# A change to a kernel

A Trainium2 kernel in raw Bass. Each change is traced through the code before it is run; then its result is given, and at the end why.

## The inputs

The reference program's inputs, by name, type and shape:

~~~text
x: float32 [64, 64, 256]
ctx_2048: float32 [64, 128, 256]
L0_xattn_Wq: float32 [256, 256]
L0_xattn_bq: float32 [256]
L0_xattn_Wkv: float32 [256, 512]
L0_xattn_bkv: float32 [512]
L0_xattn_Wp: float32 [256, 256]
L0_xattn_bp: float32 [256]
L0_attn_Wq: float32 [256, 256]
L0_attn_Wk: float32 [256, 64]
L0_attn_Wv: float32 [256, 64]
L0_attn_Wout: float32 [256, 256]
L0_ffn_gate_w: float32 [8, 256]
L0_ffn_shared_wg: float32 [352, 256]
L0_ffn_shared_wu: float32 [352, 256]
L0_ffn_shared_wd: float32 [256, 352]
L0_ffn_exp_wg: float32 [8, 176, 256]
L0_ffn_exp_wu: float32 [8, 176, 256]
L0_ffn_exp_wd: float32 [8, 256, 176]
~~~

## The kernel

This version passes the check below. Parts that the changes do not touch are left out, as marked.

~~~python
from contextlib import ExitStack
import numpy as np
import concourse.bass as bass
from concourse import mybir
# ... lines 5 to 11 stand in the diff
AX = mybir.AxisListType
P = 128
D = 256
DC = D // P
H = 16
HD = D // H
BANK = 512
ROUND = 12582912.0
# ... lines 20 to 26 stand in the diff
    QT, KT = NT // P, NK // P
    UNITS = H * QT
    CH = 2 * BANK
    NCH = NK // CH
    PARTS = 3
    KR = PARTS * HD
    CG = 4
    TG = 4
    NG = QT // TG
    x_t = a["x"].rearrange("b t d -> (b t) d").rearrange("(n p) d -> p n d", p=P)
    out_t = out.rearrange("b t d -> (b t) d").rearrange("(n p) d -> p n d", p=P)
    kT_d = nc.dram_tensor("keys_transposed", [H * KR, NK], BF16, kind="Internal").ap()
    qT_d = nc.dram_tensor("queries_transposed", [D, NT], BF16, kind="Internal").ap()
    v_d = nc.dram_tensor("value_integers", [H, P, KT * HD], F16, kind="Internal").ap()
    att_d = nc.dram_tensor("attention_outputs", [NG, P, TG, D], F32, kind="Internal").ap()
    top = ExitStack()
    with top:
        def sb(name, shape, dt, ctx=top):
            return ctx.enter_context(nc.sbuf_tensor(name, shape, dt))
# ... lines 46 to 52 left out
        def sem(name, ctx=top):
            return ctx.enter_context(nc.semaphore(name))
# ... lines 55 to 65 left out
        q_step = sb("q_step", [P, UNITS + 2], F32, mid)
# ... lines 67 to 71 left out
        v_f = sb("v_f", [P, KT, D], F32, pre)
# ... lines 73 to 76 left out
        with nc.Block() as block:
            @block.sync
            def _(sp):
                sp.dma_start(x_all[:], x_t).then_inc(s_x, 16)
                for dst, src in ((wkv_sb, a["L0_xattn_Wkv"]), (wq_sb, a["L0_xattn_Wq"]), (wp_sb, a["L0_xattn_Wp"])):
                    sp.dma_start(dst[:], src.rearrange("(c p) n -> p c n", p=P)).then_inc(s_w, 16)
# ... lines 83 to 117 left out
                        nc.vector.reciprocal(rstd[:], std[:])
                    @block.scalar
                    def _(act):
                        act.wait_ge(s_st, 2)
                        nc.scalar.activation(std[:], mean_var[:, :, 1], ACT.Sqrt, bias=eps[:]).then_inc(s_sd, 1)
        layer_norm("query")
        G = 2
        NI = KT // G
        cs = ExitStack()
        cT = [sb(f"cT{i}", [P, DC, G * P], F32, cs) for i in range(2)]
        b_low = sb("b_low", [P, 2 * D], F32, cs)
        b_mid = sb("b_mid", [P, 2 * D], BF16, cs)
        b_parts = sb("b_parts", [P, 2 * D], BF16, cs)
        ones_h = sb("ones_h", [P, P], BF16, cs)
        k_f = [sb(f"k_f{i}", [P, G, D], F32, cs) for i in range(2)]
        k_amax = sb("k_amax", [P, G, H], F32, cs)
        k_st = sb("k_st", [P, G, H], F32, cs)
        k_rst = sb("k_rst", [P, G, H], F32, cs)
        k_a = sb("k_a", [P, G, D], F32, cs)
# ... lines 137 to 143 stand in the diff
        s_bp = sem("bias_parts", cs)
        s_kv = sem("kv_ready", cs)
        s_kc = sem("keys_copied", cs)
        s_vc = sem("values_copied", cs)
        s_kch = sem("key_steps", cs)
        s_kp = sem("key_parts_ready", cs)
        s_ktp = sem("keys_transposed", cs)
        s_kts = sem("keys_transposed_copied", cs)
        s_kst = [sem(f"keys_stored{i}", cs) for i in range(2)]
        START = 2
        def after(it):
            return it + START + 1
        def heads(ap):
            return ap.rearrange("p g (h d) -> p (g h) d", d=HD)
        def spread(ap):
            return ap.rearrange("p g h -> p (g h)").unsqueeze(2).to_broadcast([P, G * H, HD])
        with nc.Block() as block:
            cT_d = a["ctx_T"].rearrange("(c p) n -> p c n", p=P)
            @block.sync
            def _(sp):
                def load(it, i):
                    sp.dma_start(cT[i][:], cT_d[:, :, bass.ds(it * G * P, G * P)]).then_inc(s_c[i], 16)
                load(0, 0)
                load(1, 1)
                with sp.Fori(0, NI // 2 - 1) as k:
                    for i in range(2):
                        it = k * 2 + i
                        sp.wait_ge(s_kv, after(it))
                        load(it + 2, i)
            @block.gpsimd
            def _(pool):
                with pool.Fori(0, NI // 2) as k:
                    for i in range(2):
# ... lines 177 to 183 stand in the diff
            def _(pe):
                pe.sem_inc(s_kv, START)
                pe.sem_inc(s_ktp, START)
                def project(it, k, i):
                    pe.wait_ge(s_c[i], 16 * (k + 1))
                    pe.wait_ge(s_kc, after(it - 2))
                    pe.wait_ge(s_vc, after(it - 2))
                    for g in range(G):
                        nc.tensor.matmul(pKV[i][:, g, :], ones_h[:], b_parts[:], start=True, stop=False)
                        for c in range(DC):
                            mm = nc.tensor.matmul(pKV[i][:, g, :], cT[i][:, c, g * P:(g + 1) * P], wkv_sb[:, c, :],
                                                  start=False, stop=c == DC - 1)
                    mm.then_inc(s_kv, 1)
                def turn(it, i):
                    pe.wait_ge(s_kp, after(it))
                    pe.wait_ge(s_kts, after(it - 2))
                    for g in range(G):
                        flat = k_parts[i][:, g].rearrange("p h r d -> p (h r d)")
                        for c in range(KC):
# ... lines 203 to 207 left out
                project(1, 0, 1)
                with pe.Fori(0, NI // 2 - 1) as k:
                    for i in range(2):
                        turn(k * 2 + i, i)
                        project(k * 2 + i + 2, k + 1, i)
                turn(NI - 2, 0)
                turn(NI - 1, 1)
            @block.scalar
            def _(act):
                act.sem_inc(s_kc, START)
                act.sem_inc(s_vc, START)
                act.sem_inc(s_kts, START)
                def copies(it, i):
                    act.wait_ge(s_kv, after(it))
                    act.wait_ge(s_kp, after(it - 2))
                    nc.scalar.copy(k_f[i][:], pKV[i][:, :, 0:D]).then_inc(s_kc, 1)
                    nc.scalar.copy(v_f[:, bass.ds(it * G, G), :], pKV[i][:, :, D:2 * D]).then_inc(s_vc, 1)
                def evacuate(it, i, stores):
# ... lines 226 to 232 stand in the diff
                for i in range(2):
                    evacuate(i, i, None)
                    copies(i + 2, i)
                with act.Fori(1, NI // 2 - 1) as k:
                    for i in range(2):
                        evacuate(k * 2 + i, i, k)
                        copies(k * 2 + i + 2, i)
                evacuate(NI - 2, 0, NI // 2 - 1)
                evacuate(NI - 1, 1, NI // 2 - 1)
            @block.vector
            def _(dve):
                dve.sem_inc(s_kp, START)
                Q = 32
                nc.vector.memset(ones_h[:], 1.0).then_inc(s_bp, 1)
                nc.vector.memset(b_parts[:], 0.0).then_inc(s_bp, 1)
                nc.vector.tensor_copy(b_mid[:], bkv_sb[:]).then_inc(s_bp, 1)
                dve.wait_ge(s_bp, 3)
                nc.vector.tensor_copy(b_parts[0:Q, :], b_mid[0:Q, :]).then_inc(s_bp, 1)
# ... lines 251 to 257 left out
                def quantise(it, i):
# ... lines 259 to 267 left out
                    link(nc.vector.tensor_scalar(k_st[:], k_amax[:], 1.0 / 127.0, EPS_STEP, ALU.mult, ALU.max))
                    link(nc.vector.reciprocal(k_rst[:], k_st[:]))
                    link(nc.vector.tensor_tensor(heads(k_a[:]), k, spread(k_rst[:]), ALU.mult))
                    link(nc.vector.tensor_scalar(k_b[:], k_a[:], ROUND, ROUND, ALU.add, ALU.subtract))
                    link(nc.vector.tensor_tensor(heads(k_a[:]), heads(k_b[:]), spread(k_st[:]), ALU.mult))
# ... lines 273 to 281 left out
        cs.close()
        NI_Q = QT // G
        qs = ExitStack()
        xn = sb("xn", [P, G, D], F32, qs)
        xT = sb("xT", [P, G, DC, P], F32, qs)
        q_f = sb("q_f", [P, G, D], F32, qs)
        q_amax = sb("q_amax", [P, G, H], F32, qs)
        q_st = sb("q_st", [P, G, H], F32, qs)
        q_rst = sb("q_rst", [P, G, H], F32, qs)
        q_a = sb("q_a", [P, G, D], F32, qs)
        q_int = sb("q_int", [P, G, D], BF16, qs)
        qT_s = sb("qT_s", [P, DC, G, P], BF16, qs)
        pX = ps("pX", [P, G, DC, P], F32, qs)
        pQ = ps("pQ", [P, G, D], F32, qs)
        pQT = ps("pQT", [P, G, DC, P], BF16, qs)
# ... lines 297 to 306 left out
        with nc.Block() as block:
            @block.gpsimd
            def _(pool):
                for it in range(NI_Q):
                    if it > 0:
                        pool.wait_ge(s_xt, it + 1)
                    for g in range(G):
                        t = it * G + g
                        last = nc.gpsimd.tensor_scalar(xn[:, g, :], x_all[:, t, :], mean_var[:, t, 0:1],
                                                       rstd[:, t:t + 1], ALU.subtract, ALU.mult)
                        last.then_inc(s_xn, 1)
            @block.tensor
            def _(pe):
                for s in (s_xt, s_q, s_qtp):
                    pe.sem_inc(s, 1)
                def project(it):
                    pe.wait_ge(s_xn, G * (it + 1))
                    pe.wait_ge(s_xc, it + 1)
                    for g in range(G):
# ... lines 326 to 330 left out
                    for g in range(G):
# ... lines 332 to 336 left out
                def turn(it):
                    pe.wait_ge(s_qi, it + 2)
                    pe.wait_ge(s_qts, it + 1)
                    for g in range(G):
# ... lines 341 to 349 left out
            def _(act):
                for s in (s_xc, s_qc, s_qts):
                    act.sem_inc(s, 1)
                def copies(it):
                    act.wait_ge(s_xt, it + 2)
                    act.wait_ge(s_q, it + 1)
                    nc.scalar.copy(xT[:].rearrange("p g c n -> p (g c n)"),
# ... lines 357 to 359 left out
                    nc.scalar.mul(q_f[:], pQ[:], 1.0 / float(np.sqrt(HD))).then_inc(s_qc, 1)
                def evacuate(it):
                    act.wait_ge(s_qtp, it + 2)
                    act.wait_ge(s_qst, 16 * it)
                    nc.scalar.copy(qT_s[:].rearrange("p c g n -> p g c n"), pQT[:]).then_inc(s_qts, 1)
# ... lines 365 to 372 left out
            def _(dve):
                dve.sem_inc(s_qi, 1)
                with dve.Fori(0, NI_Q) as it:
# ... lines 376 to 383 left out
                    link(nc.vector.tensor_scalar(q_st[:], q_amax[:], 1.0 / 127.0, EPS_STEP, ALU.mult, ALU.max))
                    link(nc.vector.tensor_scalar(q_step[:, 0:UNITS].rearrange("p (h t) -> p t h", h=H)
                                                 [:, bass.ds(it * G, G), :], q_st[:], -1.0, None, ALU.mult))
                    link(nc.vector.reciprocal(q_rst[:], q_st[:]))
                    link(nc.vector.tensor_tensor(heads(q_a[:]), heads(q_f[:]), spread(q_rst[:]), ALU.mult))
# ... lines 389 to 391 left out
            def _(sp):
                with sp.Fori(0, NI_Q) as it:
                    sp.wait_ge(s_qts, it + 2)
                    sp.dma_start(qT_d.rearrange("(c p) n -> p c n", p=P)[:, :, bass.ds(it * G * P, G * P)],
# ... lines 396 to 399 left out
        k_op = [k_area[:, i * NK:(i + 1) * NK] for i in range(2)]
# ... lines 401 to 406 left out
        v_int = sb("v_int", [P, H, KT, HD], F16, vs)
        pV = ps("pV", [P, DC, P], F32, vs)
        pVB = ps("pVB", [P, D], F32, vs)
        s_v = sem("value_steps", vs)
# ... lines 411 to 415 left out
        with nc.Block() as block:
# ... lines 417 to 421 left out
            def _(dve):
                nc.vector.tensor_reduce(v_amax[:], v_f[:].rearrange("p t c -> p c t"), AX.X, ALU.max,
                                        apply_absolute_value=True).then_inc(s_v, 1)
                dve.wait_ge(s_vp, 1)
                nc.vector.tensor_reduce(v_col[:], pV[:], AX.X, ALU.max).then_inc(s_v, 1)
                dve.wait_ge(s_v, 2)
                nc.vector.tensor_scalar(v_step[:], v_col[:], 1.0 / 127.0, EPS_STEP, ALU.mult,
                                        ALU.max).then_inc(s_v, 1)
                dve.wait_ge(s_v, 3)
                for c in range(DC):
                    nc.vector.tensor_scalar(v_diag[:, c, :], ident[:], v_step[:, c:c + 1], None,
                                            ALU.mult).then_inc(s_v, 1)
                    nc.vector.tensor_scalar(wps_sb[:, c, :], wp_sb[:, c, :], v_step[:, c:c + 1], None, ALU.mult)
                dve.wait_ge(s_vp, 2)
                nc.vector.reciprocal(v_rst[:], pVB[:]).then_inc(s_v, 1)
                dve.wait_ge(s_v, 6)
                for b in range(KT // VB):
                    part = v_f[:, b * VB:(b + 1) * VB, :]
                    nc.vector.tensor_tensor(part, part, v_rst[:].unsqueeze(1).to_broadcast([P, VB, D]),
                                            ALU.mult).then_inc(s_vi, 1)
# ... lines 442 to 446 left out
            def _(sp):
                sp.wait_ge(s_vr, KT // VB)
                sp.dma_start(v_d.rearrange("h p n -> p h n"), v_int[:].rearrange("p h k d -> p h (k d)")
                             ).then_inc(s_vd, 16)
                sp.wait_ge(s_vd, 16)
            @block.tensor
            def _(pe):
                pe.wait_ge(s_v, 1)
                for c in range(DC):
                    mm = nc.tensor.transpose(pV[:, c, :], v_amax[:, c * P:(c + 1) * P], ident[:])
                mm.then_inc(s_vp, 1)
                pe.wait_ge(s_v, 5)
                for c in range(DC):
                    mm = nc.tensor.matmul(pVB[:, c * P:(c + 1) * P], ones[:], v_diag[:, c, :], start=True, stop=True)
                mm.then_inc(s_vp, 1)
        vs.close()
        pre.close()
        WIDTH = ((4, 3, 4, 3, 2), (3, 4, 3, 4, 2))
        NM = len(WIDTH[0])
        RING = 2
# ... lines 467 to 476 stand in the diff
        v_st = [sb(f"v_st{i}", [P, KT * HD], F16, xs) for i in range(2)]
# ... lines 478 to 484 stand in the diff
        bias = [sb(f"bias{i}", [P, 1], F32, xs) for i in range(2)]
        e_sum = [sb(f"e_sum{i}", [P, TG, NE], F32, xs) for i in range(2)]
        den = sb("den", [P, TG], F32, xs)
        rden = sb("rden", [P, TG], F32, xs)
        oT = sb("oT", [P, TG, P], F32, xs)
        fold = sb("fold", [P, HD], F32, xs)
        att_g = sb("att_g", [P, TG, D], F32, xs)
        ring = [ps(f"ring{i}", [P, (4 - i) * BANK], F32, xs) for i in range(RING)]
        pO = ps("pO", [P, TG, P], F32, xs)
        s_k = [sem(f"head_keys_loaded{i}", xs) for i in range(2)]
        s_qh = [sem(f"head_queries_loaded{i}", xs) for i in range(2)]
        s_v = [sem(f"head_values_loaded{i}", xs) for i in range(2)]
        s_init = sem("values_padded", xs)
        s_pad = sem("queries_padded", xs)
        s_fold = sem("fold_ready", xs)
        s_st = sem("head_steps_staged", xs)
        s_vo = sem("head_values_staged", xs)
        s_m = sem("scores_ready", xs)
        s_mu = sem("scores_copied", xs)
# ... lines 504 to 509 stand in the diff
        s_den = sem("denominators_ready", xs)
        s_rd = sem("reciprocals_ready", xs)
        s_fin = sem("head_finished", xs)
        s_as = sem("group_stored", xs)
        s_go = sem("transfer_may_begin", xs)
        s_turn = sem("values_may_be_staged", xs)
        def scored(u, j):
            return u * NM + j + 1
        def exped(u, j):
            return u * NE + j + 1
        def ge(e, s, value):
            if not isinstance(value, int) or value > 0:
                e.wait_ge(s, value)
        def slot(u, j):
            return ring[(u * NM + j) % RING]
        def span(par, j):
            at = sum(WIDTH[par][:j]) * BANK
            return at, WIDTH[par][j]
        def to_come(hp, t, ahead):
            return (hp, t + ahead) if t + ahead < TG else (1 - hp, t + ahead - TG)
        def exists(u):
            return not isinstance(u, int) or 0 <= u < UNITS
        with nc.Block() as block:
            @block.sync
            def _(sp):
                def turn(u, t):
                    par = t % 2
# ... lines 537 to 544 stand in the diff
                with sp.Fori(1, HEADS) as i:
                    for t in range(TG):
                        turn(i * TG + t, t)
            @block.gpsimd
            def _(pool):
                def load_keys(g, h, b):
                    cols = bass.ds(g * TG * P, TG * P)
                    pool.dma_start(k_op[b][0:KR, :], kT_d[h * KR:(h + 1) * KR, :]).then_inc(s_k[b], 16)
                    for r in range(PARTS):
                        pool.dma_start(q_op[b][r * HD:(r + 1) * HD, :], qT_d[h * HD:(h + 1) * HD, cols]
                                       ).then_inc(s_qh[b], 16)
                def load_values(h, b):
                    pool.dma_start(v_st[b][:], v_d[h]).then_inc(s_v[b], 16)
                def stage_steps(g, h):
                    nc.gpsimd.tensor_copy(step[h % 2][:], q_step[:, bass.ds(g * TG + h * QT, TG)]).then_inc(s_st, 1)
# ... lines 560 to 582 stand in the diff
                stage_steps(0, 1)
                pool.wait_ge(s_pad, 2)
                load_keys(0, 0, 0)
                load_values(0, 0)
                load_keys(0, 1, 1)
                load_values(1, 1)
                pool.wait_ge(s_init, 2)
                for b in range(2):
                    pool.wait_ge(s_v[b], 16)
                    stage_values(b)
# ... lines 593 to 609 stand in the diff
            def _(pe):
                def scores(j, b, t):
                    at, width = span(t % 2, j)
                    for n in range(width):
                        mm = nc.tensor.matmul(slot(t, j)[:, n * BANK:(n + 1) * BANK], q_op[b][:, t * P:(t + 1) * P],
# ... lines 615 to 622 stand in the diff
                    for n in range(KT):
                        mm = nc.tensor.matmul(pO[32 * (n % CG):32 * (n % CG) + 32, t, :], v_op[b][:, n, :],
                                              nT[t % 2][:, n, :], start=n < CG, stop=n >= KT - CG)
                    mm.then_inc(s_av, 1)
                def fold_groups(i):
                    pe.wait_ge(s_oc, i + 1)
                    for t in range(TG):
                        mm = nc.tensor.matmul(pO[:, t, 0:HD], oT[:, t, :], fold[:], start=True, stop=True)
                    mm.then_inc(s_of, 1)
                def period(i, hp, t):
                    u = i * TG + t
                    for x in PE_STEPS:
                        if x[0] in "MN":
                            j, ahead = int(x[1]), 1 if x[0] == "M" else 2
                            if exists(u + ahead):
                                b, to = to_come(hp, t, ahead)
                                if x == "N0" and to == 0:
                                    pe.wait_ge(s_k[b], (i + 2 - b) * 8 + 8)
                                    pe.wait_ge(s_qh[b], (i + 2 - b) * 24 + 24)
# ... lines 642 to 652 stand in the diff
                pe.wait_ge(s_k[0], 16)
                pe.wait_ge(s_qh[0], 16 * PARTS)
                for j in range(NM + 2):
                    if j >= RING:
                        pe.wait_ge(s_mu, j + 1 - RING)
                    scores(j % NM, 0, j // NM)
                for hp in range(2):
                    for t in range(TG):
                        period(hp, hp, t)
                with pe.Fori(1, HEADS // 2 - 1) as pair:
                    for hp in range(2):
                        for t in range(TG):
                            period(pair * 2 + hp, hp, t)
# ... lines 666 to 672 stand in the diff
                def copy_scores(u, j, b, t):
                    at, width = span(t % 2, j)
                    first, last = at // EW, (at + width * BANK - 1) // EW
                    if j == 0 or first < last or at % EW == 0:
                        ge(dve, s_eu, exped(u - 2, last))
                    dve.wait_ge(s_m, scored(u, j))
                    nc.vector.tensor_scalar(score[t % 2][:, at:at + width * BANK], slot(t, j)[:, 0:width * BANK],
                                            step[b][:, t:t + 1], None, ALU.mult, ALU.min,
                                            accum_out=m_part[t % 2][:, j:j + 1]).then_inc(s_mu, 1)
                def make_bias(u, par):
                    dve.wait_ge(s_mu, scored(u, NM - 1))
                    nc.vector.tensor_scalar(m_rest[par][:], m_part[par][:], LN255, None, ALU.add, ALU.min,
                                            accum_out=bias[par][:]).then_inc(s_b, 1)
                def denominators(i, b):
                    dve.wait_ge(s_eu, exped(i * TG + TG - 1, NE - 1))
                    ge(dve, s_rd, i)
                    nc.vector.tensor_reduce(den[:], e_sum[b][:], AX.X, ALU.add).then_inc(s_den, 1)
                def invert(i):
                    dve.wait_ge(s_den, i + 1)
                    ge(dve, s_fin, i)
                    nc.vector.reciprocal(rden[:], den[:]).then_inc(s_rd, 1)
                def finish(i, g, h):
                    if h == 0:
                        ge(dve, s_as, g * 16)
                    dve.wait_ge(s_of, i + 1)
                    dve.wait_ge(s_rd, i + 1)
                    nc.vector.tensor_tensor(att_g[:, :, h * HD:(h + 1) * HD], pO[:, :, 0:HD],
                                            rden[:].unsqueeze(2).to_broadcast([P, TG, HD]), ALU.mult).then_inc(s_fin, 1)
                def period(g, h, t):
                    par, hp, i = t % 2, h % 2, g * H + h
                    u = i * TG + t
                    b, t1 = to_come(hp, t, 1)
                    for x in DVE_STEPS:
                        if x in ("D0", "D1", "D2", "D3", "D4"):
                            if exists(u + 1):
                                if x == "D0" and t1 == 0:
                                    dve.wait_ge(s_st, i + 2)
# ... lines 710 to 727 stand in the diff
                for h in range(H):
                    for t in range(TG):
                        period(0, h, t)
                with dve.Fori(1, NG - 1) as g:
                    for h in range(H):
                        for t in range(TG):
                            period(g, h, t)
                for h in range(H):
                    for t in range(TG):
                        period(NG - 1, h, t)
                denominators(HEADS - 1, 1)
                invert(HEADS - 1)
                finish(HEADS - 1, NG - 1, H - 1)
            @block.scalar
            def _(act):
                def exponential(u, i, hp, t, j):
                    par = t % 2
                    if j == 0:
                        act.wait_ge(s_b, u + 1)
                        ge(act, s_av, u - 1)
                        if t == 0:
                            ge(act, s_den, i - 1)
                    nc.scalar.activation(n_op[par][:, j * EW:(j + 1) * EW], score[par][:, j * EW:(j + 1) * EW], ACT.Exp,
                                         bias=bias[par][:], scale=-1.0,
                                         accum_out=e_sum[hp][:, t, j:j + 1]).then_inc(s_eu, 1)
                def copy_products(i):
                    act.wait_ge(s_av, i * TG + TG)
                    ge(act, s_of, i)
                    nc.scalar.copy(oT[:], pO[:]).then_inc(s_oc, 1)
                def period(i, hp, t):
                    for x in ACT_STEPS:
                        if x[0] == "E":
                            exponential(i * TG + t, i, hp, t, int(x[1]))
                        elif t == 1 and exists(i - 1):
                            copy_products(i - 1)
                for hp in range(2):
                    for t in range(TG):
                        period(hp, hp, t)
                with act.Fori(1, HEADS // 2) as pair:
                    for hp in range(2):
                        for t in range(TG):
                            period(pair * 2 + hp, hp, t)
                copy_products(HEADS - 1)
        xs.close()
        pj = ExitStack()
        att = sb("att", [P, NG, TG, D], F32, pj)
# ... lines 774 to 777 left out
        s_g = [sem(f"group_loaded{g}", pj) for g in range(NG)]
# ... lines 779 to 784 left out
        with nc.Block() as block:
            @block.sync
            def _(sp):
                for g in range(NG):
# ... lines 789 to 794 left out
            def _(pe):
                pe.sem_inc(s_at, START)
                pe.sem_inc(s_y, START)
                def turn(t):
                    i = t % 2
                    if t % TG == 0:
                        pe.wait_ge(s_g[t // TG], 16)
                    if t >= 2:
                        pe.wait_ge(s_ac, after(t - 2))
                    for c in range(DC):
                        mm = nc.tensor.transpose(pA[i][:, c, :], att[:, t // TG, t % TG, c * P:(c + 1) * P], ident[:])
# ... lines 806 to 818 left out
            def _(act):
                act.sem_inc(s_ac, START)
                with act.Fori(0, QT // 2) as k:
                    for i in range(2):
# ... lines 823 to 825 left out
                        nc.scalar.copy(aT[i][:], pA[i]).then_inc(s_ac, 1)
            @block.vector
            def _(dve):
                dve.sem_inc(s_r, START)
# ... lines 830 to 878 left out
        with nc.Block() as block:
            @block.sync
            def _(sp):
                at = 0
                for src in (a["L0_attn_Wq"], a["L0_attn_Wk"], a["L0_attn_Wv"]):
                    n = src.shape[1]
                    sp.dma_start(wqkv_sb[:, :, at:at + n], src.rearrange("(c p) n -> p c n", p=P)).then_inc(s_sw, 16)
# ... lines 886 to 890 left out
            def _(pool):
                nc.gpsimd.memset(rms_eps[:], RMS_EPS).then_inc(s_ep, 1)
                for t in range(QT):
                    if t >= 2:
                        pool.wait_ge(s_yt, t - 1)
                    nc.gpsimd.tensor_scalar(y_n[t % 2][:], x_all[:, t, :], mean_var[:, t, 0:1], rstd[:, t:t + 1],
                                            ALU.subtract, ALU.mult).then_inc(s_yn, 1)
# ... lines 898 to 930 left out
            def _(act):
                act.sem_inc(s_yc, 1)
                act.sem_inc(s_sq, 1)
                def copy_tokens(t, i):
                    act.wait_ge(s_yt, t + 1)
                    nc.scalar.copy(yT[i][:], pB[i][:]).then_inc(s_yc, 1)
# ... lines 937 to 954 left out
            def _(dve):
                dve.sem_inc(s_cp, 2 * START)
# ... lines 957 to 965 left out
                for n, width in enumerate((D, KD)):
                    last = nc.vector.tensor_scalar(squares[:, :, n], squares[:, :, n], 1.0 / width, None, ALU.mult)
# ... lines 968 to 972 left out
                nc.vector.tensor_scalar(rms_r[:, :, 0], rms_r[:, :, 0], 1.0 / float(np.sqrt(HD)), None, ALU.mult)
                nc.vector.tensor_tensor(qkv[:, :, D:QK], qkv[:, :, D:QK],
                                        rms_r[:, :, 1:2].to_broadcast([P, QT, KD]), ALU.mult)
# ... lines 976 to 981 left out
        with nc.Block() as block:
# ... lines 983 to 985 left out
            def _(dve):
                for n in range(QT // RT):
                    qk = qkv[:, n * RT:(n + 1) * RT, 0:QK].rearrange("p t (h d) -> p t h d", d=HD)
                    r = rot[n % 2][:].rearrange("p t (h d) -> p t h d", d=HD)
                    for half in range(2):
                        to, frm = slice(half * HH, (half + 1) * HH), slice((1 - half) * HH, (2 - half) * HH)
                        nc.vector.tensor_tensor(r[:, :, :, to], qk[:, :, :, frm],
                                                sin[:, to].unsqueeze(1).unsqueeze(1).to_broadcast(
                                                    [P, RT, QK // HD, HH]), ALU.mult).then_inc(s_ro, 1)
                    dve.wait_ge(s_ro, 2 * n + 2)
                    nc.vector.tensor_tensor(qk, qk, cos.unsqueeze(1).unsqueeze(1).to_broadcast([P, RT, QK // HD, HD]),
                                            ALU.mult).then_inc(s_rc, 1)
# ... lines 998 to 1039 left out
        with nc.Block() as block:
# ... lines 1041 to 1047 left out
            def _(pool):
                pool.sem_inc(s_bd, DC * NB * START)
                for i in range(2):
                    nc.gpsimd.memset(v_bd[i][:], 0.0).then_inc(s_vz, 1)
                def place_keys(t, i):
                    pool.wait_ge(s_qkc, after(t))
                    pool.wait_ge(s_l, after(t - 2))
                    for c in range(DC):
                        for b in range(NB):
                            nc.gpsimd.tensor_tensor(
                                k_bd[i][:, c, b], kT[i][:, c, b * B:(b + 1) * B].unsqueeze(1).to_broadcast([P, HC, B]),
                                head_mask[:].unsqueeze(2).to_broadcast([P, HC, B]), ALU.mult).then_inc(s_bd, 1)
# ... lines 1060 to 1066 left out
            def _(pe):
                for s in (s_qk, s_l, s_pt, s_en, s_et, s_o):
                    pe.sem_inc(s, START)
                def keys(t, i):
                    pe.wait_ge(s_kr, after(t))
                    pe.wait_ge(s_qkc, after(t - 1))
                    for c in range(DC):
                        nc.tensor.transpose(pK[:, 0, c, :], q_s[i][:, c * P:(c + 1) * P], ident[:])
                        mm = nc.tensor.transpose(pK[:, 1, c, :], k_rep[i][:].rearrange("p h d -> p (h d)")
                                                 [:, c * P:(c + 1) * P], ident[:])
                    mm.then_inc(s_qk, 1)
# ... lines 1078 to 1115 left out
                def step(t, i, left):
# ... lines 1117 to 1120 left out
                    if left >= 2:
                        keys(t + 2, i)
                    turn_mixed(t)
                    output(t)
                keys(0, 0)
                keys(1, 1)
# ... lines 1127 to 1129 left out
            def _(act):
                for s in (s_kr, s_qkc, s_p, s_pc, s_ect):
                    act.sem_inc(s, START)
                def gather(t, i):
                    act.wait_ge(s_qk, after(t - 2))
                    nc.scalar.copy(q_s[i][:], qkv[:, bass.ds(t, 1), 0:D].rearrange("p a n -> p (a n)"))
                    k_src = qkv[:, bass.ds(t, 1), D:QK].rearrange("p a (k d) -> p (a k) d", d=HD)
                    nc.scalar.copy(k_rep[i][:].rearrange("p (k g) d -> p k g d", g=GH),
                                   k_src.unsqueeze(2).to_broadcast([P, KH, GH, HD])).then_inc(s_kr, 1)
                def copy_keys(t, i):
# ... lines 1140 to 1142 left out
                    nc.scalar.copy(qT[i][:], pK[:, 0])
                    nc.scalar.copy(kT[i][:], pK[:, 1]).then_inc(s_qkc, 1)
# ... lines 1145 to 1151 left out
                def step(t, i, left):
                    act.wait_ge(s_pt, after(t))
                    act.wait_ge(s_en, after(t - 1))
                    nc.scalar.copy(pT_s[:], pP[:]).then_inc(s_pc, 1)
# ... lines 1156 to 1161 left out
                    nc.scalar.copy(eT[:], pF).then_inc(s_ect, 1)
# ... lines 1163 to 1172 left out
            def _(dve):
                for s, n in ((s_vb, 2 * NB), (s_lm, 1), (s_ls, 1), (s_lc, 2), (s_ec, 1), (s_x2, 1)):
                    dve.sem_inc(s, n * START)
                dve.wait_ge(s_vz, 2)
                def place_values(t, i):
# ... lines 1178 to 1180 left out
                    for b in range(NB):
                        for half in range(2):
                            rows = slice(half * B, (half + 1) * B)
                            src = own if b == half else other
                            nc.vector.tensor_copy(v_bd[i][rows, b, :, half, :], src[rows]).then_inc(s_vb, 1)
# ... lines 1186 to 1193 left out
                def step(t, i, left):
# ... lines 1195 to 1203 left out
                    nc.vector.tensor_tensor(enc[:], pE.rearrange("p (h d) -> p h d", d=HD),
                                            p_rec[:].unsqueeze(2).to_broadcast([P, H, HD]), ALU.mult).then_inc(s_ec, 1)
# ... lines 1206 to 1222 left out
        NE = a["member"].shape[0] // PARTS
        SH = NE - E
# ... lines 1225 to 1234 left out
        member = sb("member", [PARTS * NE, F], BF16, mo)
        wT = sb("wT", [PARTS * NE, QT * P], BF16, mo)
# ... lines 1237 to 1239 left out
        weight = sb("weight", [P, QT, NE], F32, mo)
        r1 = ExitStack()
        z_n = [sb(f"z_n{i}", [P, D], F32, r1) for i in range(2)]
        before = sb("before", [P, E, E], F32, r1)
# ... lines 1244 to 1250 left out
        member_f = sb("member_f", [PARTS * NE, F], F32, r1)
        w_low = sb("w_low", [P, QT, NE], F32, r1)
        w_parts = sb("w_parts", [P, QT, PARTS, NE], BF16, r1)
# ... lines 1254 to 1266 left out
        with nc.Block() as block:
            @block.sync
            def _(sp):
                sp.dma_start(gate_sb[:], a["gate"].rearrange("(c p) n -> p c n", p=P)).then_inc(s_gw, 16)
                for dst, src in ((wg_sb, a["up_gate"]), (wu_sb, a["up"])):
                    sp.dma_start(dst[:], src.rearrange("(c p) n -> p c n", p=P)).then_inc(s_mw, 16)
# ... lines 1273 to 1284 left out
            def _(pe):
# ... lines 1286 to 1306 left out
                for t in range(QT):
                    mm = nc.tensor.transpose(pW[0:PARTS * NE, t * P:(t + 1) * P],
# ... lines 1309 to 1311 left out
            def _(act):
                for t in range(QT):
                    act.wait_ge(s_zt, t + 1)
                    nc.scalar.copy(zT[:, :, t, :], pZ[t % 2][:]).then_inc(s_zc, 1)
# ... lines 1316 to 1318 left out
                nc.scalar.copy(member[:], member_f[:])
                act.wait_ge(s_wt, 1)
                nc.scalar.copy(wT[:, 0:QT * P // 2], pW[0:PARTS * NE, 0:QT * P // 2])
            @block.vector
            def _(dve):
# ... lines 1324 to 1328 left out
                for t in range(QT):
                    if t >= 2:
                        dve.wait_ge(s_zt, t - 1)
                    nc.vector.tensor_scalar(z_n[t % 2][:], x_all[:, t, :], mean_var[:, t, 0:1], rstd[:, t:t + 1],
                                            ALU.subtract, ALU.mult).then_inc(s_zn, 1)
# ... lines 1334 to 1339 left out
                link(nc.vector.tensor_tensor(eq[:], eq[:], before[:].unsqueeze(1).to_broadcast([P, QT, E, E]),
                                             ALU.mult))
# ... lines 1342 to 1344 left out
                link(nc.vector.tensor_tensor(chosen[:], score[:], rank[:], ALU.mult))
# ... lines 1346 to 1348 left out
                link(nc.vector.tensor_tensor(chosen[:], chosen[:], total_r[:].unsqueeze(2).to_broadcast([P, QT, E]),
                                             ALU.mult))
                nc.vector.memset(weight[:, :, 0:SH], 1.0)
                link(nc.vector.tensor_scalar(weight[:, :, SH:NE], chosen[:], SCALE, None, ALU.mult))
# ... lines 1353 to 1358 left out
                nc.vector.tensor_copy(wT[:, QT * P // 2:QT * P], pW[0:PARTS * NE, QT * P // 2:QT * P])
# ... lines 1360 to 1375 left out
        with nc.Block() as block:
            @block.tensor
            def _(pe):
                for s in (s_up, s_d):
                    pe.sem_inc(s, START)
# ... lines 1381 to 1406 left out
            def _(act):
                act.sem_inc(s_si, START)
# ... lines 1409 to 1416 left out
            def _(dve):
                for s in (s_hu, s_h, s_a):
                    dve.sem_inc(s, START)
                def gated(blk, f, i):
                    dve.wait_ge(s_si, after(blk * NF + f))
                    dve.wait_ge(s_h, after(blk * NF + f - 2))
                    nc.vector.tensor_tensor(h_up[i][0:rows[f], :], h_gate[i][0:rows[f], :], pUp[i][0:rows[f], :],
                                            ALU.mult).then_inc(s_hu, 1)
                def weighted(blk, f, i):
                    dve.wait_ge(s_hu, after(blk * NF + f))
                    dve.wait_ge(s_d, after(blk * TB - 1))
                    nc.vector.tensor_tensor(hidden[0:rows[f], f, :], h_up[i][0:rows[f], :], pWt[i][0:rows[f], :],
                                            ALU.mult).then_inc(s_h, 1)
# ... lines 1430 to 1485 left out
~~~

## The check

Each version is built for the chip and then run in the instruction-level simulator with its race detector on. The run must end, and the outputs must be finite and agree with the reference within bounds. A version can fail by a data race, a semaphore race, a deadlock, NaN or inf, wrong values, a read of memory that it has not written, or a refusal by the build. The simulator fills memory that was never written with NaN and refuses most reads of bytes that still belong to an earlier tile.

## Change 1, to the kernel above

~~~diff
--- before.py
+++ after.py
@@ -5,7 +5,7 @@
 F32 = mybir.dt.float32
 BF16 = mybir.dt.bfloat16
 U16 = mybir.dt.uint16
-I32 = mybir.dt.int32
+U8 = mybir.dt.uint8
 F16 = mybir.dt.float16
 ACT = mybir.ActivationFunctionType
 ALU = mybir.AluOpType
@@ -20,7 +20,6 @@
 LN255 = float(np.log(255.0))
 EPS_STEP = 1e-8
 LN_EPS = 1e-5
-UNDO = float(2 ** 24)
 def build(nc, a, out):
     NT = a["x"].shape[0] * a["x"].shape[1]
     NK = a["ctx_T"].shape[1]
@@ -137,7 +136,7 @@
         k_b = sb("k_b", [P, G, D], F32, cs)
         k_parts = [sb(f"k_parts{i}", [P, G, H, PARTS, HD], BF16, cs) for i in range(2)]
         KC = H * KR // P
-        kT_s = [sb(f"kT_s{i}", [P, KC, G, P], BF16, cs) for i in range(2)]
+        kT_s = [sb(f"kT_s{i}", [P, KC, P, G], BF16, cs) for i in range(2)]
         pKV = [ps(f"pKV{i}", [P, G, 2 * D], F32, cs) for i in range(2)]
         pKT = [ps(f"pKT{i}", [P, G, 2 * BANK], BF16, cs) for i in range(2)]
         s_c = [sem(f"ctx_loaded{i}", cs) for i in range(2)]
@@ -177,7 +176,7 @@
                         it = k * 2 + i
                         pool.wait_ge(s_kts, after(it))
                         pool.dma_start(kT_d.rearrange("(c p) n -> p c n", p=P)[:, :, bass.ds(it * G * P, G * P)],
-                                       kT_s[i][:].rearrange("p c g n -> p c (g n)")).then_inc(s_kst[i], 16)
+                                       kT_s[i][:].rearrange("p c n g -> p c (n g)")).then_inc(s_kst[i], 16)
                 for i in range(2):
                     pool.wait_ge(s_kst[i], 16 * (NI // 2))
             @block.tensor
@@ -226,7 +225,7 @@
                     act.wait_ge(s_ktp, after(it))
                     if stores is not None:
                         act.wait_ge(s_kst[i], 16 * stores)
-                    nc.scalar.copy(kT_s[i][:].rearrange("p c g n -> p g c n"),
+                    nc.scalar.copy(kT_s[i][:].rearrange("p c n g -> p g c n"),
                                    pKT[i][:, :, 0:KC * P].rearrange("p g (c n) -> p g c n", n=P)).then_inc(s_kts, 1)
                 copies(0, 0)
                 copies(1, 1)
@@ -467,10 +466,12 @@
         NE = 4
         EW = NK // NE
         EK = KT // NE
+        EP = EK // 2
+        PAIRS = KT // 2
         HEADS = NG * H
-        PE_STEPS = "M2 FOLD M3 M4 AV N0 N1".split()
-        DVE_STEPS = "D0 BIAS DEN D1 INV D2 FIN D3 D4".split()
-        ACT_STEPS = "OC E0 E1 E2 E3".split()
+        PE_STEPS = "M2 M3 AV M4 N0 N1 FOLD".split()
+        DVE_STEPS = "D0 BIAS FIN DEN D1 INV D2 D3 D4".split()
+        ACT_STEPS = "E0 E1 E2 OC E3".split()
         assert NM % RING == 1 and all(sum(w) * BANK == NK for w in WIDTH)
         xs = ExitStack()
         q_op = [sb(f"q_op{i}", [P, TG * P], BF16, xs) for i in range(2)]
@@ -478,7 +479,8 @@
         v_op = [sb(f"v_op{i}", [P, KT, 32], F16, xs) for i in range(2)]
         step = [sb(f"step{i}", [P, TG], F32, xs) for i in range(2)]
         score = [sb(f"scores{i}", [P, NK], F32, xs) for i in range(2)]
-        n_op = [sb(f"n_op{i}", [P, NK], U16, xs) for i in range(2)]
+        n_op = [sb(f"n_op{i}", [P, NK], U8, xs) for i in range(2)]
+        pairs = [sb(f"pairs{i}", [P, PAIRS, P], U16, xs) for i in range(2)]
         nT = [sb(f"nT{i}", [P, KT, P], F16, xs) for i in range(2)]
         m_part = [sb(f"m_part{i}", [P, NM], F32, xs) for i in range(2)]
         m_rest = [sb(f"m_rest{i}", [P, NM], F32, xs) for i in range(2)]
@@ -504,6 +506,7 @@
         s_b = sem("bias_ready", xs)
         s_eu = sem("exp_done", xs)
         s_n = [[sem(f"turned{p}{j}", xs) for j in range(NE)] for p in range(2)]
+        s_un = sem("integers_unpacked", xs)
         s_av = sem("value_product_done", xs)
         s_oc = sem("head_products_copied", xs)
         s_of = sem("head_products_folded", xs)
@@ -537,8 +540,8 @@
                     for j in range(NE):
                         sp.wait_ge(s_eu, exped(u, j))
                         sp.sem_inc(s_go, 1)
-                        sp.dma_start(nT[par][:, j * EK:(j + 1) * EK, :],
-                                     n_op[par][:, j * EW:(j + 1) * EW].bitcast(F16),
+                        sp.dma_start(pairs[par][:, j * EP:(j + 1) * EP, :],
+                                     n_op[par][:, j * EW:(j + 1) * EW].bitcast(U16),
                                      transpose=True).then_inc(s_n[par][j], 16)
                 for t in range(TG):
                     turn(t, t)
@@ -560,23 +563,46 @@
                 def stage_values(b):
                     nc.gpsimd.tensor_copy(v_op[b][:, :, 0:HD], v_st[b][:].rearrange("p (k d) -> p k d", d=HD)
                                           ).then_inc(s_vo, 1)
-                def head(g, h, i, more):
-                    b = h % 2
-                    pool.wait_ge(s_mu, scored((i - 2) * TG + TG - 1, NM - 1))
-                    stage_steps(g, h)
-                    load_keys(g, h, b)
-                    pool.wait_ge(s_v[b], 16 * (g * (H // 2) + h // 2 + 1))
-                    ge(pool, s_av, (i - 2) * TG + TG)
+                def values(i, b, h, more):
+                    pool.wait_ge(s_v[b], (i + 2 - b) * 8)
+                    ge(pool, s_av, (i - 1) * TG)
                     pool.sem_inc(s_turn, 1)
                     stage_values(b)
                     if more:
                         pool.wait_ge(s_vo, i + 1)
                         pool.sem_inc(s_turn, 1)
                         load_values((h + 2) % H, b)
+                def keys(g, h, i):
+                    pool.wait_ge(s_mu, scored((i - 2) * TG + TG - 1, NM - 1))
+                    stage_steps(g, h)
+                    load_keys(g, h, h % 2)
                 def store(g):
                     pool.wait_ge(s_fin, (g + 1) * H)
                     pool.sem_inc(s_turn, 1)
                     pool.dma_start(att_d[bass.ds(g, 1)].rearrange("a p t d -> (a p) t d"), att_g[:]).then_inc(s_as, 16)
+                def unpack(u, t, j):
+                    par = t % 2
+                    pool.wait_ge(s_n[par][j], (u + 2 - par) * 8)
+                    if j == 0:
+                        ge(pool, s_av, u - 1)
+                    pool.sem_inc(s_turn, 1)
+                    src = pairs[par][:, j * EP:(j + 1) * EP, :].rearrange("p a b -> p (a b)").bitcast(U8).rearrange(
+                        "p (a b c) -> p a c b", c=2, b=P)
+                    nc.gpsimd.tensor_copy(nT[par][:, j * EK:(j + 1) * EK, :].rearrange("p (a c) b -> p a c b", c=2), src
+                                          ).then_inc(s_un, 1)
+                def head(g, h, i):
+                    for t in range(TG):
+                        u = i * TG + t
+                        unpack(u, t, 0)
+                        if t == 3 and exists(u + 2 * TG):
+                            keys(g + (h + 2) // H, (h + 2) % H, i + 2)
+                        unpack(u, t, 1)
+                        if t == 3 and h == 0 and exists(u - H * TG):
+                            store(g - 1)
+                        unpack(u, t, 2)
+                        unpack(u, t, 3)
+                        if t == 1 and (not isinstance(i, int) or 2 <= i + 1 < HEADS):
+                            values(i + 1, (h + 1) % 2, (h + 1) % H, exists(u + 3 * TG))
                 for b in range(2):
                     nc.gpsimd.memset(v_op[b][:], 0.0).then_inc(s_init, 1)
                 stage_steps(0, 0)
@@ -593,17 +619,13 @@
                 for b in range(2):
                     pool.wait_ge(s_vo, b + 1)
                     load_values(2 + b, b)
-                for h in range(2, H):
-                    head(0, h, h, True)
+                for h in range(H):
+                    head(0, h, h)
                 with pool.Fori(1, NG - 1) as g:
                     for h in range(H):
-                        head(g, h, g * H + h, True)
-                        if h == 1:
-                            store(g - 1)
+                        head(g, h, g * H + h)
                 for h in range(H):
-                    head(NG - 1, h, (NG - 1) * H + h, h + 2 < H)
-                    if h == 1:
-                        store(NG - 2)
+                    head(NG - 1, h, (NG - 1) * H + h)
                 store(NG - 1)
                 pool.wait_ge(s_as, 16 * NG)
             @block.tensor
@@ -615,8 +637,7 @@
                                               k_op[b][:, at + n * BANK:at + (n + 1) * BANK], start=True, stop=True)
                     mm.then_inc(s_m, 1)
                 def value_product(u, i, b, t):
-                    for j in range(NE):
-                        pe.wait_ge(s_n[t % 2][j], (u + 2 - t % 2) * 8)
+                    pe.wait_ge(s_un, (u + 1) * NE)
                     if t == 0:
                         pe.wait_ge(s_vo, i + 1)
                         ge(pe, s_fin, i)
@@ -642,11 +663,11 @@
                                 pe.wait_ge(s_mu, scored(u + ahead, j - RING))
                                 scores(j, b, to)
                         elif x == "AV":
-                            if exists(u - 1):
-                                if t > 0:
-                                    value_product(u - 1, i, hp, t - 1)
+                            if exists(u - 2):
+                                if t > 1:
+                                    value_product(u - 2, i, hp, t - 2)
                                 else:
-                                    value_product(u - 1, i - 1, 1 - hp, TG - 1)
+                                    value_product(u - 2, i - 1, 1 - hp, t - 2 + TG)
                         elif t == 1 and exists(i - 1):
                             fold_groups(i - 1)
                 pe.wait_ge(s_fold, CG)
@@ -666,7 +687,8 @@
                 for hp in range(2):
                     for t in range(TG):
                         period(HEADS - 2 + hp, hp, t)
-                value_product(UNITS - 1, HEADS - 1, 1, TG - 1)
+                for t in range(TG - 2, TG):
+                    value_product(UNITS - TG + t, HEADS - 1, 1, t)
                 fold_groups(HEADS - 1)
             @block.vector
             def _(dve):
@@ -710,18 +732,18 @@
                                 copy_scores(u + 1, int(x[1]), b, t1)
                         elif x == "BIAS":
                             make_bias(u, par)
-                        elif t == 1 and exists(i - 1):
+                        elif t == 1 and exists(i - 1) and x != "FIN":
                             if x == "DEN":
                                 denominators(i - 1, 1 - hp)
                             elif x == "INV":
                                 invert(i - 1)
-                            else:
-                                finish(i - 1, g, (h - 1) % H)
+                        elif t == 2 and exists(i - 1) and x == "FIN":
+                            finish(i - 1, g, (h - 1) % H)
                 for i in range(2):
                     nc.vector.memset(q_op[i][:].bitcast(F32), 0.0).then_inc(s_pad, 1)
                 for g in range(CG):
                     nc.vector.tensor_scalar(fold[32 * g:32 * g + 32, :], ident[32 * g:32 * g + 32, 32 * g:32 * g + HD],
-                                            UNDO, None, ALU.mult).then_inc(s_fold, 1)
+                                            1.0, None, ALU.mult).then_inc(s_fold, 1)
                 dve.wait_ge(s_st, 1)
                 for j in range(NM):
                     copy_scores(0, j, 0, 0)
~~~

### Trace

1. Hunks in diff order.
- Imports: I32 goes, U8 arrives.
- `UNDO` removed.
- `kT_s` becomes `[P, KC, P, G]`. The store view and ScalarE evacuation view follow it.
- Constants: `EP`, `PAIRS`, and the step orders of PE, DVE and ACT.
- `n_op` becomes U8; new `pairs` (2 x `[P, PAIRS, P]` U16).
- New semaphore `s_un`.
- SP transposes `n_op` as U16 into `pairs`.
- Pool: `values` and `keys` are split out of `head`, `unpack` is new, and `head` drives all heads.
- `value_product` waits on `s_un`, and AV lags two units instead of one. The PE tail gains a product.
- FIN moves to t == 2. The `fold` scale becomes 1.0.

2. Shapes. WIDTH sums to 16 banks, so NK = 8192, KT = 64, EW = 2048, EK = 16, EP = 8, PAIRS = 32. `n_op` falls from 32768 to 16384 bytes per partition over both buffers. `pairs` adds 2*32*128*2 = 16384. Net growth is zero.

3. Does the key order match the values? Transposing u16 columns gives `pairs[q, a, p]` = bytes 256a+2q and 256a+2q+1 of row p. The view `"p (a b c) -> p a c b"` sends byte c to `nT[q, 2a+c, p]`, so block 2a+c, partition q holds score column 256a+2q+c. `v_op` block 2a+c, partition q holds key 256a+128c+q. The key store writes, for `it`, position 2n+g from token block g, row n: column 256it+2n+g holds key 256it+128g+n. With it=a, n=q, g=c the two agree. Softmax sums and minima do not depend on column order.

4. View legality. The `kT_s` write has shape [P, 2, 6, 128], equal to the PSUM source, and its "(n g)" store is contiguous. The unpack source and destination are both [P, 8, 2, 128], both in SBUF, so GpSimd may touch them. The transpose reads [128, 1024] two-byte elements and fills [128, 8, 128]. Each destination starts at a multiple of 2048 bytes within the tile. The Trainium skill's DMA page lists "2-byte (bf16, fp16)" for the transpose; U16 has the width but is not a named dtype. The moved bits are the same, and whether the builder tests dtype or width is not printed. This remains a small open risk.

5. Do the values fit U8? The bias is ln 255 plus the minimum of the negated scores, so the exponential peaks at 255 up to a tiny relative error. The skill's exp error of up to 165 ULP is about 2e-5 relative, or 0.005 at 255, well below half an integer. The old path read integers as fp16 subnormals (n * 2^-24) and multiplied by 2^24 in `fold`. The new path converts to true fp16 integers, exact up to 255, with fold 1.0. The scales agree.

6. Are `pairs`, `n_op` and `nT` reused too early? SP has no wait on Pool. It waits on `exped(u, j)`. E0 of u waits `s_av >= u-1`, so products through u-2 are done. Product u-2 waited for `s_un >= (u-1)*4`, all unpacks through u-2. Each unpack waited for `s_n[par][j] >= (u+2-par)*8` (16 at u=0, 16 at u=1, 32 at u=2), the full completion. So both `n_op` and `pairs` are free before E(u) and its DMA. `nT` is rewritten by `unpack(u, t, 0)` after `ge(pool, s_av, u - 1)`, and j = 1..3 follow that wait on Pool. PE reads `nT` only after all four increments.

7. Can `s_n` be met by the wrong DMA? The DMA for u+2 needs E(u+2), hence product u, hence the unpack that waited for u. Only one DMA per semaphore is in flight.

8. Pool bookkeeping, keys. Head i at t=3 stages head i+2 after `s_mu >= scored(i*4+3, 4)`. That covers every reader of `step[b]`, `k_op[b]`, `q_op[b]`. Two initial stagings plus one per head satisfy `s_st >= i+2`. For i=0, head 2's keys are the second load of buffer 0, 32. PE at i=1, N0, t=2 waits (1+2-0)*8+8 = 32. `exists(u + 2*TG)` stops it at head HEADS-3, and `g + (h+2)//H` crosses the group correctly at h=14, 15.

9. Pool bookkeeping, values. The first call is at head 1, t=1, for head 2: `s_v[0] >= 32`, meeting the initial load and the reload. Head 3 asks 32 of `s_v[1]`. `s_av >= (i-1)*4` covers head i-2, the former user of `v_op[b]`. It equals the wait just met by `unpack(u, 1, 0)`, so it adds no blocking. `s_vo >= i+1` precedes the next load into `v_st[b]`. `exists(u+3*TG)` allows a load for staged head+2 only when it exists.

10. Does the two-unit lag deadlock? In period u PE runs M2, M3 for u+1, then AV(u-2). M3 needs D1(u+1), which needs at most E(u-1); that needs `s_av >= u-2`, supplied in PE period u-1. AV(u-2) needs unpacks of u-2, whose E needs only product u-4. M4, N0 and N1 follow, with N0 waiting D3 and N1 waiting D4 of DVE period u. D4 waits M4, which depends on neither N0 nor N1. No cycle appears.

11. Head turnover, first trip i=1. The last product of head 0 (unit 3) runs in PE period 5 (t=1). ACT E0(5) needs `s_av >= 4`, then OC waits `s_av >= 4` as well. FOLD ends PE period 5 and waits `s_oc >= 1`. DVE FIN is in period 6 (t=2), after D0 and BIAS; D0(7) needs N0(7), issued before FOLD, and E0(5), ahead of OC. FIN then waits `s_of >= 1` and `s_rd >= 1` (INV at t=1). PE period 6 AV is unit 4, t=0, waiting `s_fin >= 1`; M3 there waits D1 after FIN, and FIN needs nothing of PE period 6. It closes.

12. Is `pO` overwritten while read? OC reads it between AV(3) and FOLD, guarded by `s_av` and `s_oc`. FIN reads it before `s_fin`, and the next head's first product waits for that. `ring` takes 4+3 banks and `pO` one, so no other write shares its bank.

13. `den`, `rden`, `e_sum`: DEN(i-1) waits `s_rd >= i-1`; INV waits `s_fin >= i-1`, supplied at t=2 of head i-1. E at head i+1, t=0 waits `s_den >= i`, supplied at head i, t=1. Ordered and reachable.

14. Stores. `store(g-1)` sits in head gH at t=3 and waits `s_fin >= gH`, which DVE gives at t=2 of that head with no need of the following unpacks. DVE's `s_as >= 16g` falls at head gH+1, t=2, later than that store. For g=0 `exists(3-64)` is false.

15. The tail. PE's last period does product UNITS-3; the added loop does UNITS-2 and UNITS-1 with t=2, 3 and `nT` parity 0, 1. Pool's last unpack waits `s_av >= UNITS-2`, already given. OC, FOLD, FIN and `store(NG-1)` then follow.

16. Weighing. No race, cycle or value error was found. The riskiest new access is the SP transpose into `pairs[par]`, which has no direct Pool wait; it is closed by `pe.wait_ge(s_un, (u + 1) * NE)` through `s_av` and E0. What remains is builder acceptance of a U16 transpose. A pass is forecast.

Verdict before the run: it passes the check (chance of passing: 85 in 100).

### Result

The version passed the check. It also gave the right result on a Trainium2 chip.

## Why change 1 passed

A near version produced NaN or inf:

~~~text
NonfiniteError: n_op0 has 3 nan elements, 0.002288818359375%
~~~

From that version to this one:

~~~diff
--- before.py
+++ after.py
@@ -481,5 +481,5 @@
         score = [sb(f"scores{i}", [P, NK], F32, xs) for i in range(2)]
         n_op = [sb(f"n_op{i}", [P, NK], U8, xs) for i in range(2)]
-        pairs = [sb(f"pairs{i}", [P, PAIRS, P], F16, xs) for i in range(2)]
+        pairs = [sb(f"pairs{i}", [P, PAIRS, P], U16, xs) for i in range(2)]
         nT = [sb(f"nT{i}", [P, KT, P], F16, xs) for i in range(2)]
         m_part = [sb(f"m_part{i}", [P, NM], F32, xs) for i in range(2)]
@@ -542,5 +542,5 @@
                         sp.sem_inc(s_go, 1)
                         sp.dma_start(pairs[par][:, j * EP:(j + 1) * EP, :],
-                                     n_op[par][:, j * EW:(j + 1) * EW].bitcast(F16),
+                                     n_op[par][:, j * EW:(j + 1) * EW].bitcast(U16),
                                      transpose=True).then_inc(s_n[par][j], 16)
                 for t in range(TG):
~~~

The easiest place to break was the type of the packed bytes. `n_op` is now U8, so one two-byte element holds two neighbouring integers, and the upper one becomes the high byte. Read as F16, a high byte of 124 to 127 or 252 to 255 sets all exponent bits: NaN, or infinity when the low byte is 0 and the high byte is 124 or 252. Integers up to 255 reach those values.

The near version viewed them through `.bitcast(F16)`. Its message counts 3 nan elements in `n_op0`, 0.002288818359375%. That is 3 of 131072 = 128 x 1024, exactly one `EW` slice of 2048 bytes per partition seen as two-byte elements. The passing lines, `.bitcast(U16)` and `pairs` as U16, give every bit pattern an integer meaning.

The kernel before the change also used `.bitcast(F16)`, safely: there one U16 held a single integer of at most about 255, so the high byte was 0 and the F16 was zero or a finite subnormal.

The rule comes from the message and the format of F16. The fault is likely the checker's finiteness test on the transpose's source. Whether the chip's transpose would move such bits unharmed under the F16 view is not shown here. The ordering of `pairs` holds through `pe.wait_ge(s_un, (u + 1) * NE)`, then `s_av`, then the wait before E0.

The trace in hindsight. The forecast was right. Step 6 decided the reuse of `pairs`, `n_op` and `nT`; steps 3 and 5 decided order and scale. The gap is in step 4: it said "The moved bits are the same" and asked only whether U16 is accepted, not why F16 had to go once two bytes share an element. Step 5 had the old subnormal values in hand, yet did not apply them to packed pairs. The result settles the doubt of step 4: the build takes a U16 transpose, and the chip gave the right result. Step 5 relied on rounding in the conversion to U8, which no printed line states; the right result agrees with it.

To carry over. When small integers are packed two to a 16-bit element, check every float view of those bytes, even in a pure move: a view that was finite with one integer per element can become NaN or infinity.
